# A change to a kernel

A Trainium2 kernel in raw Bass. Each change is traced through the code before it is run; then its result is given, and at the end why.

## The inputs

From the reference program:

~~~python
kernel_name = 'mk_adaln_ffn_d2_seqx_r8_b5ac9a'
~~~

The reference program's inputs, by name, type and shape:

~~~text
x: float32 [32, 32, 256]
itok_B_0_7: int32 [32]
fside_8xS_0: float32 [8, 32]
itok_B_1_198: int32 [32]
L0_cond_weights: float32 [8, 32, 32]
L0_ffn_w1: float32 [1024, 256]
L0_ffn_b1: float32 [1024]
L0_ffn_w2: float32 [256, 1024]
L0_ffn_b2: float32 [256]
L1_cond_weights: float32 [200, 32, 32]
L1_ffn_wa: float32 [256, 16]
L1_ffn_rg: float32 [16, 256, 128]
L1_ffn_rgb: float32 [16, 128]
L1_ffn_rw1: float32 [16, 256, 128]
L1_ffn_rb1: float32 [16, 128]
L1_ffn_rw2: float32 [16, 128, 256]
L1_ffn_rb2: float32 [16, 256]
L1_ffn_sg: float32 [2, 256, 128]
L1_ffn_sgb: float32 [2, 128]
L1_ffn_sw1: float32 [2, 256, 128]
L1_ffn_sb1: float32 [2, 128]
L1_ffn_sw2: float32 [2, 128, 256]
L1_ffn_sb2: float32 [2, 256]
~~~

## The kernel

This version passes the check below. Parts that the changes do not touch are left out, as marked.

~~~python
import numpy as np
import concourse.bass as bass
from concourse import mybir
from contextlib import ExitStack
P = 128
B, C, D = 32, 32, 256
NT = B * C // P
BT = P // C
KD = D // P
F1 = 1024
KF = F1 // P
E, SH, TOPK = 16, 2, 2
F = 128
N0, N1 = 8, 200
EPS_RMS, EPS_Q, QMAX = 1e-6, 1e-5, 127.0
MAGIC = 1.5 * 2.0 ** 23
REGION = P + B * C
GROUP = 2
NS = (B * C * TOPK + E * (P - 1)) // P
REST_FROM = NS
LAG_SUM = 6
POOL_SUMS = (0, 3, 6)
EARLY = 0
RING = 4
WCOLS = 3 * D
DO = 2 * D
SECOND, PLACE, ROW = D, D + 1, D + 2
def gate_at(k):
    return 2 * F * k
def up_at(k):
    return 2 * F * k + F
def adaln_moe(nc, x, idx, table0, table1, w1t, b1, w2t, b2, wa, wshared, bshared, wrouted, brouted, bdown, out):
    f32, bf16, i32, u32 = mybir.dt.float32, mybir.dt.bfloat16, mybir.dt.int32, mybir.dt.uint32
    ALU, ACT, AX = mybir.AluOpType, mybir.ActivationFunctionType, mybir.AxisListType
    ctx = ExitStack()
    with ctx:
        def sb(name, shape, dt=f32):
            return ctx.enter_context(nc.sbuf_tensor(name, shape, dt))
        def ps(name, shape, dt=f32):
            return ctx.enter_context(nc.psum_tensor(name, shape, dt))
        def sem(name):
            return ctx.enter_context(nc.semaphore(name))
        def sems(name, n):
            return [sem(f"{name}{i}") for i in range(n)]
        slot_in = nc.dram_tensor("slot_in", [E * REGION, ROW], f32).ap()
        token_out = nc.dram_tensor("token_out", [NT * P * TOPK + NS * P, D], f32).ap()
# ... lines 47 to 53 left out
        blk1 = sb("blk1", [P, NT, P])
        blkmask = sb("blkmask", [P, BT])
        x_sb = sb("x_sb", [P, NT, D])
        xb_sb = sb("xb_sb", [P, NT, D])
        x1_sb = sb("x1_sb", [P, NT, D])
        y_sb = sb("y_sb", [P, NT, ROW])
        yT_sb = sb("yT_sb", [P, KD, NT, P])
# ... lines 61 to 68 left out
        b1_sb = sb("b1_sb", [P, F1])
        b2_sb = sb("b2_sb", [P, D])
        wa_sb = sb("wa_sb", [P, KD, E])
        bdown_sb = sb("bdown_sb", [E + SH, D])
        ones_f = sb("ones_f", [P, P])
        ones_b = sb("ones_b", [P, P], bf16)
        before_b = sb("before_b", [P, P], bf16)
# ... lines 76 to 82 left out
        st = [sb(f"stats{n}", [P, 8, NT]) for n in range(2)]
# ... lines 84 to 95 left out
        top = sb("top", [P, NT, 8])
        topi = sb("topi", [P, NT, 8], u32)
        topf = sb("topf", [P, NT, TOPK])
        prob = sb("prob", [P, NT, TOPK])
        psum2 = sb("psum2", [P, NT])
        oneh = sb("oneh", [P, NT, TOPK, E])
        onep = sb("onep", [P, NT, TOPK, E])
        chosen = sb("chosen", [P, NT, E], bf16)
        comb = sb("comb", [P, NT, E + SH])
        combT = sb("combT", [E + SH, NT, P])
        eidx = sb("eidx", [P, E])
        full = sb("full", [P, NT])
        tidx = sb("tidx", [P, NS])
# ... lines 109 to 112 left out
        first = sb("first", [P, E])
# ... lines 114 to 119 left out
        before = sb("before", [P, NS])
# ... lines 121 to 134 left out
        wsh = sb("wsh", [P, SH, WCOLS])
        bsh = sb("bsh", [P, 2, SH])
        shg = sb("shg", [P, 2, 4 * P])
        shy = sb("shy", [P, SH, NT * P])
        base = x1_sb
        xr = sb("xr", [P, RING, ROW])
        dest = sb("dest", [P, NS], i32)
        xrT = sb("xrT", [P, 2, KD, P])
# ... lines 143 to 146 left out
        rr = x_sb[:, 0:RING, :]
        res = h0
        SS, AMAX, VAR, RINV, LIM, INV, SCALE, DEQ = range(8)
        S = [ps(f"S{i}", [P, 512]) for i in range(2)]
        T = [ps(f"T{i}", [P, 512]) for i in range(2)]
        M = [ps(f"M{i}", [P, 1024]) for i in range(2)]
        def T_f(i, n):
            return T[i][:, 0:n * P].rearrange("p (k m) -> p k m", m=P)
        def group(names):
            return (sem(n) for n in names.split())
        d_idx, d_x, d_w1, d_w2, d_b, d_bx, d_wa, d_wsh, d_empty, d_brow = group("d_idx d_x d_w1 d_w2 d_b d_bx d_wa d_wsh d_empty d_brow")
        d_cond0 = sems("d_cond0_", NT)
        d_cond1, d_scatter, d_out = group("d_cond1 d_scatter d_out")
        d_we, d_xr, d_rr = sems("d_we", E), sems("d_xr", RING), sems("d_rr", RING)
        d_pick = sems("d_pick", NT)
        p_const, p_pow, p_blk1, p_xb, p_own, p_sum, p_rq0 = group("p_const p_pow p_blk1 p_xb p_own p_sum p_rq0")
        v_own, v_empty, v_row, v_blk0, v_mean, v_h0, v_max0, v_var, v_scale = group(
            "v_own v_empty v_row v_blk0 v_mean v_h0 v_max0 v_var v_scale")
        v_turned, v_pre, v_max1, v_x1, v_chosen, v_second, v_comb, v_count, v_slot, v_window, v_tex = group(
            "v_turned v_pre v_max1 v_x1 v_chosen v_second v_comb v_count v_slot v_window v_tex")
        v_shy, v_base, v_xrT, v_dest, v_gub, v_yr = group("v_shy v_base v_xrT v_dest v_gub v_yr")
        v_res = sems("v_res", NT)
        a_sign, a_sq0, a_gelu, a_sq1, a_rq1, a_y, a_aff, a_shg, a_gl, a_yrT, a_rr, a_comb, a_abs, a_scaled, a_taken = group(
            "a_sign a_sq0 a_gelu a_sq1 a_rq1 a_y a_aff a_shg a_gl a_yrT a_rr a_comb a_abs a_scaled a_taken")
        t_mean, t_c0, t_turn, t_mm1, t_mm2, t_c1, t_logit, t_rank, t_tot = group(
            "t_mean t_c0 t_turn t_mm1 t_mm2 t_c1 t_logit t_rank t_tot")
        t_sh, t_base, t_xr, t_gu, t_yr, t_dn = group("t_sh t_base t_xr t_gu t_yr t_dn")
        P_ALL = 14
        HALF = NT // 2
        LAG_UP, LAG_GELU, LAG_MAX, LAG_Q1, LAG_TURN, LAG_DOWN, LAG_C1, LAG_YT, LAG_LOGIT, LAG_RANK = 1, 2, 3, 7, 8, 9, 10, 11, 12, 13
        STEPS = NT + LAG_RANK - 1
        def second_half(i):
            return range(HALF + 2 * i, HALF + 2 * i + 2) if i < 2 else ()
        def at(i, lag):
            return i - lag if 0 <= i - lag < NT else None
        turns = {}
        for i in range(STEPS):
            for kind, lag in (("q0", 0), ("q1a", LAG_TURN), ("q1b", LAG_TURN), ("y", LAG_YT)):
                if at(i, lag) is not None:
                    turns[kind, at(i, lag)] = len(turns)
        for h in range(2):
            turns["comb", h] = len(turns)
        taken = {}
        for kind, g in turns:
            by_scalar = kind == "q0"
# ... lines 192 to 195 left out
        def _(sp):
            sp.dma_start(idx_sb[:, :, :], idx.partition_broadcast(P)).then_inc(d_idx, 16)
            sp.dma_start(w1_sb, w1t.rearrange("(k p) o -> p k o", p=P)).then_inc(d_w1, 16)
            sp.wait_ge(d_cond0[HALF - 1], 16)
            sp.dma_start(w2_sb, w2t.rearrange("(k p) o -> p k o", p=P)).then_inc(d_w2, 16)
            sp.dma_start(b1_sb[:, :], b1.partition_broadcast(P)).then_inc(d_b, 16)
            sp.dma_start(wa_sb[:, :, :], wa.rearrange("(k p) e -> p k e", p=P)).then_inc(d_wa, 16)
            sp.dma_start(bdown_sb[:, :], bdown).then_inc(d_wa, 16)
            for e in range(SH):
                sp.dma_start(wsh[:, e, :], wshared[e]).then_inc(d_wsh, 16)
            sp.dma_start(bsh[:, :, :], bshared).then_inc(d_wsh, 16)
            sp.wait_ge(v_empty, 1)
            sp.wait_ge(t_c0, NT)
            sp.dma_start(slot_in.rearrange("(e p) d -> p e d", p=REGION)[0:P],
                         empty[:, :, :].to_broadcast([P, E, ROW])).then_inc(d_empty, 16)
            sp.wait_ge(a_sign, 2)
            sp.wait_ge(a_abs, 2)
            sp.dma_start(brow, brouted.partition_broadcast(P)).then_inc(d_brow, 16)
            for e in range(E):
                last = ((e + 1) * WCOLS - 1) // F1
                sp.wait_ge(a_rq1, min(last + 1, NT))
                if last >= NT:
                    sp.wait_ge(a_gelu, NT)
                if last >= NT + 2:
                    sp.wait_ge(t_turn, turns["q1b", NT - 1] + 1)
                sp.dma_start(wres[:, e, :], wrouted[e]).then_inc(d_we[e], 16)
            def load(t, s, n, row):
                if n:
                    sp.wait_ge(t_xr, t - RING + 1)
                    sp.wait_ge(v_dest, t - RING + 1)
                sp.dma_start(xr[:, s, :], slot_in[bass.ds(row, P), :]).then_inc(d_xr[s], 16)
            sp.wait_ge(d_scatter, 16 * NT * TOPK)
            sp.wait_ge(v_window, 1)
            for t in range(NS):
                if t % 8 == 0:
# ... lines 231 to 244 left out
        def _(pool):
            nc.gpsimd.iota(pidx[:, :], [[0, 1]], base=0, channel_multiplier=1).then_inc(p_const, 1)
            own = 0
            def made(ins):
                nonlocal own
                own += 1
                ins.then_inc(p_own, 1)
                pool.wait_ge(p_own, own)
# ... lines 253 to 265 left out
            def inverse_root(layer, half):
                c = slice(half * HALF, (half + 1) * HALF)
                pool.wait_ge(v_var, 2 * layer + half + 1)
                nc.gpsimd.tensor_tensor(st[layer][:, RINV, c], st[layer][:, VAR, c], halfneg[:, c], ALU.pow).then_inc(p_pow, 1)
# ... lines 270 to 281 left out
            nc.gpsimd.affine_select(out=before_b[:, :], in_=before_b[:, :], pattern=[[-1, P]], compare_op=ALU.is_ge,
                                    fill=1.0, base=0, channel_multiplier=1).then_inc(p_const, 1)
            made(nc.gpsimd.memset(lower[:, :, :], 0.0))
            nc.gpsimd.affine_select(out=lower[:, :, :], in_=lower[:, :, :], pattern=[[-1, E], [1, E]], compare_op=ALU.is_ge,
                                    fill=1.0, base=0, channel_multiplier=0).then_inc(p_const, 1)
            nc.gpsimd.iota(eidx[:, :], [[1, E]], base=0, channel_multiplier=0,
                           allow_small_or_imprecise_dtypes=True).then_inc(p_const, 1)
            nc.gpsimd.iota(tidx[:, :], [[1, NS]], base=0, channel_multiplier=0,
                           allow_small_or_imprecise_dtypes=True).then_inc(p_const, 1)
            nc.gpsimd.iota(full[:, :], [[P, NT]], base=0, channel_multiplier=0,
                           allow_small_or_imprecise_dtypes=True).then_inc(p_const, 1)
            nc.gpsimd.iota(y_sb[:, :, PLACE], [[TOPK * P, NT]], base=0, channel_multiplier=TOPK,
                           allow_small_or_imprecise_dtypes=True).then_inc(p_const, 1)
            nc.gpsimd.iota(spare[:, :], [[P, NS]], base=TOPK * P * NT, channel_multiplier=1,
                           allow_small_or_imprecise_dtypes=True).then_inc(p_const, 1)
            nc.gpsimd.iota(begin[:, :], [[REGION, E]], base=P, channel_multiplier=0,
                           allow_small_or_imprecise_dtypes=True).then_inc(p_const, 1)
            nc.gpsimd.iota(part[:, :], [[0, 1]], base=0, channel_multiplier=1,
                           allow_small_or_imprecise_dtypes=True).then_inc(p_const, 1)
            nc.gpsimd.memset(comb[:, :, E:E + SH], 1.0).then_inc(p_const, 1)
            inverse_root(1, 0)
            pool.wait_ge(d_cond1, 16 * NT)
            for g in range(NT):
                nc.gpsimd.tensor_tensor(blk1[:, g, :].rearrange("p (q c) -> p q c", q=BT),
                                        cond1[:, g, :].unsqueeze(1).to_broadcast([P, BT, C]),
                                        blkmask[:, :].unsqueeze(2).to_broadcast([P, BT, C]), ALU.mult).then_inc(p_blk1, 1)
            pool.wait_ge(d_x, 32)
            pool.wait_ge(d_bx, 16)
            for g in range(NT):
                nc.gpsimd.tensor_tensor(xb_sb[:, g, :], x_sb[:, g, :], b2_sb[:, :], ALU.add).then_inc(p_xb, 1)
            inverse_root(1, 1)
            pool.wait_ge(d_empty, 16)
            for g in range(NT):
                if g % GROUP == 0:
                    pool.wait_ge(v_slot, g // GROUP + 1)
                    pool.wait_ge(v_second, g // GROUP + 1)
                pool.wait_ge(a_y, g + 1)
                for k in range(TOPK):
                    nc.gpsimd.indirect_dma_start(slot_in, bass.IndirectOffsetOnAxis(ap=slot[:, g, k:k + 1], axis=0),
                                                 y_sb[:, g, :], None).then_inc(d_scatter, 16)
            for g in range(NT):
                nc.gpsimd.tensor_tensor(base[:, g, :], x1_sb[:, g, :], y_sb[:, g, 0:D], ALU.add).then_inc(p_sum, 1)
            def send(t, s):
                pool.wait_ge(a_rr, t + 1)
                pool.wait_ge(v_dest, t + 1)
                nc.gpsimd.indirect_dma_start(token_out, bass.IndirectOffsetOnAxis(ap=dest[:, t:t + 1], axis=0),
                                             rr[:, s, :], None).then_inc(d_rr[s], 16)
            for t in range(NS):
                send(t, t % RING)
            for n, g in enumerate(POOL_SUMS):
                pool.wait_ge(v_base, g + 1)
                pool.wait_ge(a_scaled, n + 1)
                made(nc.gpsimd.tensor_tensor(base[:, g, :], base[:, g, :], picked[:, g, 0:D], ALU.add))
                nc.gpsimd.tensor_tensor(res[:, g, :], base[:, g, :], picked[:, g, D:2 * D], ALU.add).then_inc(v_res[g], 1)
        @block.scalar
        def _(act):
            act.dma_start(x_sb[:, 0:HALF, :], x[0:HALF * P].rearrange("(g p) d -> p g d", p=P)).then_inc(d_x, 16)
            act.dma_start(x_sb[:, HALF:NT, :], x[HALF * P:].rearrange("(g p) d -> p g d", p=P)).then_inc(d_x, 16)
            act.dma_start(b2_sb[:, :], b2.partition_broadcast(P)).then_inc(d_bx, 16)
            act.wait_ge(v_empty, 2)
            act.wait_ge(d_w1, 16)
            nc.scalar.activation(w1s[:, :, :], w1_sb, ACT.Sign).then_inc(a_sign, 1)
            def abs_sum(n, w):
                nc.scalar.activation(hid[:, 2 * n:2 * n + 2, :].rearrange("p g n -> p (g n)"), w.rearrange("p k o -> p (k o)"), ACT.Abs,
                                     accum_out=wabs[:, n:n + 1]).then_inc(a_abs, 1)
            abs_sum(0, w1_sb)
            def square0(g):
                act.wait_ge(v_h0, g + 1)
                if g >= 2:
                    act.wait_ge(a_sq0, g - 1)
                nc.scalar.activation(junk0[:, g % 2, :], h0[:, g, :], ACT.Square, accum_out=st[0][:, SS, g:g + 1]).then_inc(a_sq0, 1)
# ... lines 353 to 356 left out
            for i in range(STEPS):
# ... lines 358 to 378 left out
                if (g := at(i, LAG_C1)) is not None:
                    act.wait_ge(t_c1, g + 1)
                    nc.scalar.activation(y_sb[:, g, 0:D], S[1][:, 0:D], ACT.Copy).then_inc(a_y, 1)
                if (g := at(i, LAG_LOGIT)) is not None and g % GROUP == GROUP - 1:
                    act.wait_ge(t_logit, g + 1)
                    nc.scalar.activation(aff[:, g - GROUP + 1:g + 1, :], M[1][:, 0:GROUP * E].rearrange("p (g e) -> p g e", e=E),
                                         ACT.Sigmoid).then_inc(a_aff, 1)
                if i == 0:
                    act.wait_ge(a_abs, 2)
                    nc.scalar.activation(w2s[:, :, :], w2_sb, ACT.Sign).then_inc(a_sign, 1)
            nc.scalar.activation(warm[:, 1:2], ones_f[:, 0:1], ACT.Gelu)
            act.wait_ge(d_wsh, 16 * (SH + 1))
            for n in range(2 * SH):
                act.wait_ge(t_sh, n + 1)
                if n >= 2:
                    act.wait_ge(v_shy, n - 1)
                nc.scalar.activation(shg[:, n % 2, :], M[n % 2][:, 0:4 * P], ACT.Gelu,
                                     bias=bsh[:, 0, n % SH:n % SH + 1]).then_inc(a_shg, 1)
                if n == 1:
                    for h in range(2):
                        u = turns["comb", h]
                        act.wait_ge(t_turn, u + 1)
                        nc.scalar.activation(combT[:, h * 4:(h + 1) * 4, :], T_f(u % 2, 4)[0:E + SH], ACT.Copy).then_inc(a_comb, 1)
            def gate(t, b, first):
                act.wait_ge(v_gub, t + 1)
                if not first:
                    act.wait_ge(v_yr, t - 1)
                nc.scalar.activation(gl[:, b, :], gub[:, b, 0:F], ACT.Gelu).then_inc(a_gl, 1)
            def turned(t, b, first):
                act.wait_ge(t_yr, t + 1)
                if not first:
                    act.wait_ge(t_dn, t - 1)
                nc.scalar.activation(yrT[:, b, :], M[1][:, b * 512:b * 512 + P], ACT.Copy).then_inc(a_yrT, 1)
            def rows(t, b, s, n):
                act.wait_ge(t_dn, t + 1)
                if n:
                    act.wait_ge(d_rr[s], 16 * n)
                nc.scalar.activation(rr[:, s, :], S[b][:, 0:D], ACT.Copy).then_inc(a_rr, 1)
            for i in range(NS + 3):
                if 0 <= (t := i - 3) < NS:
                    rows(t, t % 2, t % RING, t // RING)
                if 0 <= (t := i - 2) < NS:
                    turned(t, t % 2, t < 2)
                if 0 <= (t := i) < NS:
                    gate(t, t % 2, t < 2)
            act.wait_ge(v_comb, 1)
            for g in POOL_SUMS:
                act.wait_ge(d_pick[g], 16)
                for k in range(TOPK):
                    last = nc.scalar.activation(picked[:, g, k * D:(k + 1) * D], picked[:, g, k * D:(k + 1) * D], ACT.Copy,
                                                scale=prob[:, g, k:k + 1])
                last.then_inc(a_scaled, 1)
        @block.vector
        def _(dve):
            own = 0
            def then(ins):
                nonlocal own
                own += 1
                ins.then_inc(v_own, 1)
                dve.wait_ge(v_own, own)
            dve.wait_ge(p_const, 1)
            then(nc.vector.tensor_scalar(cidx[:, :], pidx[:, :], C - 1, None, ALU.bitwise_and))
            nc.vector.memset(empty[:, :, :], 0.0).then_inc(v_empty, 1)
# ... lines 442 to 450 left out
            def block0(g):
                dve.wait_ge(d_cond0[g], 16)
                nc.vector.tensor_tensor(blk0[:, g, :].rearrange("p (q c) -> p q c", q=BT),
                                        cond0[:, g, 0:C].unsqueeze(1).to_broadcast([P, BT, C]),
                                        blkmask[:, :].unsqueeze(2).to_broadcast([P, BT, C]), ALU.mult).then_inc(v_blk0, 1)
            def stats0(g):
                dve.wait_ge(t_c0, g + 1)
                nc.vector.tensor_scalar(h0[:, g, :], S[g % 2][:, 0:D], cond0[:, g, C:C + 1], None, ALU.add).then_inc(v_h0, 1)
                dve.wait_ge(v_h0, g + 1)
                nc.vector.tensor_reduce(st[0][:, AMAX, g:g + 1], h0[:, g, :], AX.X, ALU.max, apply_absolute_value=True).then_inc(v_max0, 1)
            def mean(n):
                dve.wait_ge(t_mean, n + 1)
                nc.vector.tensor_scalar(wmean[:, n:n + 1], (M[0], S[1])[n][:, n:n + 1], 1.0 / (D * F1), None, ALU.mult).then_inc(v_mean, 1)
                dve.wait_ge(v_mean, n + 1)
            def variances(layer, half, width):
                c = slice(half * HALF, (half + 1) * HALF)
                s = st[layer]
                dve.wait_ge((a_sq0, a_sq1)[layer], (half + 1) * HALF)
                nc.vector.tensor_scalar(s[:, VAR, c], s[:, SS, c], 1.0 / width, EPS_RMS, ALU.mult, ALU.add).then_inc(v_var, 1)
            def scales(layer, half, width):
                c = slice(half * HALF, (half + 1) * HALF)
                s = st[layer]
                dve.wait_ge(p_pow, 2 * layer + half + 1)
                dve.wait_ge((v_max0, v_max1)[layer], (half + 1) * HALF)
                then(nc.vector.tensor_tensor(s[:, LIM, c], s[:, AMAX, c], s[:, RINV, c], ALU.mult))
                then(nc.vector.tensor_scalar(s[:, LIM, c], s[:, LIM, c], width ** -0.5, EPS_Q, ALU.mult, ALU.max))
                then(nc.vector.reciprocal(s[:, INV, c], s[:, LIM, c]))
                then(nc.vector.tensor_scalar(s[:, INV, c], s[:, INV, c], QMAX * width ** -0.5, None, ALU.mult))
                nc.vector.tensor_tensor(s[:, SCALE, c], s[:, INV, c], s[:, RINV, c], ALU.mult).then_inc(v_scale, 1)
                then(nc.vector.tensor_scalar(s[:, DEQ, c], s[:, LIM, c], wmean[:, layer:layer + 1], 1.0 / QMAX, ALU.mult, ALU.mult))
            def turned(kind, g, dst, n, rounded):
                u = turns[kind, g]
                dve.wait_ge(t_turn, u + 1)
                if rounded:
                    nc.vector.tensor_scalar(dst, T_f(u % 2, n), -MAGIC, None, ALU.add).then_inc(v_turned, 1)
                else:
                    nc.vector.tensor_copy(dst, T_f(u % 2, n)).then_inc(v_turned, 1)
# ... lines 488 to 498 left out
            def shared(n):
                dve.wait_ge(a_shg, n + 1)
                nc.vector.scalar_tensor_tensor(shy[:, n % SH, (n // SH) * 4 * P:(n // SH + 1) * 4 * P], M[n % 2][:, 4 * P:8 * P],
                                               bsh[:, 1, n % SH:n % SH + 1], shg[:, n % 2, :], ALU.add, ALU.mult).then_inc(v_shy, 1)
            def choose(q):
                c = range(q * GROUP, (q + 1) * GROUP)
                G = slice(q * GROUP, (q + 1) * GROUP)
# ... lines 506 to 518 left out
            def slots(q):
                G = slice(q * GROUP, (q + 1) * GROUP)
                dve.wait_ge(t_rank, q + 1)
                then(nc.vector.tensor_tensor(place[:, G, :], M[1][:, 512:512 + GROUP * E].rearrange("p (g e) -> p g e", e=E),
                                             begin[:, :].unsqueeze(1).to_broadcast([P, GROUP, E]), ALU.add))
                then(nc.vector.tensor_tensor(placed[:, G, :, :], oneh[:, G, :, :],
                                             place[:, G, :].unsqueeze(2).to_broadcast([P, GROUP, TOPK, E]), ALU.mult))
                then(nc.vector.tensor_reduce(slotf[:, G, :], placed[:, G, :, :], AX.X, ALU.add))
                nc.vector.tensor_copy(slot[:, G, :], slotf[:, G, :]).then_inc(v_slot, 1)
            dve.wait_ge(d_b, 16)
            for i in range(STEPS):
# ... lines 530 to 545 left out
                if (g := at(i, LAG_UP)) is not None:
                    dve.wait_ge(t_mm1, g + 1)
                    if g >= 2:
                        dve.wait_ge(a_gelu, g - 1)
                    nc.vector.scalar_tensor_tensor(pre[:, g % 2, :], M[g % 2][:, :], st[0][:, DEQ, g:g + 1], b1_sb[:, :],
                                                   ALU.mult, ALU.add).then_inc(v_pre, 1)
                if i == 2:
                    scales(0, 1, D)
                if (g := at(i, LAG_MAX)) is not None and g % HALF == HALF - 1:
                    scales(1, g // HALF, F1)
                if (g := at(i, LAG_DOWN)) is not None:
                    dve.wait_ge(t_mm2, g + 1)
                    dve.wait_ge(p_xb, g + 1)
                    nc.vector.scalar_tensor_tensor(x1_sb[:, g, :], S[0][:, 0:D], st[1][:, DEQ, g:g + 1], xb_sb[:, g, :],
                                                   ALU.mult, ALU.add).then_inc(v_x1, 1)
                if (g := at(i, LAG_YT)) is not None:
                    turned("y", g, yT_sb[:, :, g, :], KD, False)
# ... lines 563 to 565 left out
                    slots(g // GROUP)
            then(nc.vector.tensor_tensor(psum2[:, :], top[:, :, 0], top[:, :, 1], ALU.add))
            then(nc.vector.reciprocal(psum2[:, :], psum2[:, :]))
            then(nc.vector.tensor_tensor(prob[:, :, :], top[:, :, 0:TOPK], psum2[:, :].unsqueeze(2).to_broadcast([P, NT, TOPK]), ALU.mult))
            slots(NT // GROUP - 1)
            then(nc.vector.tensor_tensor(onep[:, :, :, :], oneh[:, :, :, :], prob[:, :, :].unsqueeze(3).to_broadcast([P, NT, TOPK, E]), ALU.mult))
            nc.vector.tensor_tensor(comb[:, :, 0:E], onep[:, :, 0, :], onep[:, :, 1, :], ALU.add).then_inc(v_comb, 1)
            shared(0)
            dve.wait_ge(t_tot, 1)
            nc.vector.tensor_copy(count[:, :], S[1][:, 0:E]).then_inc(v_count, 1)
            dve.wait_ge(v_count, 1)
            nc.vector.tensor_tensor(grows[:, :], count[:, 1:E], count[:, 0:E - 1], ALU.subtract)
            then(nc.vector.tensor_tensor(more[:, :, :], count[:, :].unsqueeze(2).to_broadcast([P, E, NT]),
# ... lines 579 to 596 left out
            then(nc.vector.tensor_scalar(starts[:, :], starts[:, :], float(P), None, ALU.add))
            nc.vector.scalar_tensor_tensor(window[:, :], texf[:, :], float(REGION), starts[:, :], ALU.mult, ALU.add).then_inc(v_window, 1)
            then(nc.vector.scalar_tensor_tensor(bound[:, :], gone[:, :], part[:, :], spare[:, :], ALU.is_gt, ALU.mult))
            nc.vector.tensor_copy(tex[:, :], texf[:, :]).then_inc(v_tex, 1)
            shared(2)
            shared(3)
            def rest(g):
                dve.wait_ge(t_base, g + 1)
                dve.wait_ge(p_sum, g + 1)
                nc.vector.tensor_tensor(base[:, g, :], base[:, g, :], T[g % 2][:, 0:D], ALU.add).then_inc(v_base, 1)
            for g in range(EARLY):
                rest(g)
            def experts(t, n):
                return nc.values_load_multi_w_load_instructions(
                    tex[0:1, t:t + n], engines=[mybir.EngineType.DVE], min_val=0, max_val=E - 1,
                    skip_runtime_bounds_check_because="the routing keeps it below the number of experts")[1]
            def rows_turned(t, b, s, first):
                dve.wait_ge(t_xr, t + 1)
                if not first:
                    dve.wait_ge(t_gu, t - 1)
                nc.vector.tensor_copy(xrT[:, b, :, :], T_f(b, KD)).then_inc(v_xrT, 1)
                then(nc.vector.scalar_tensor_tensor(owner[:, s:s + 1], xr[:, s, SECOND:PLACE], texf[:, t:t + 1],
                                                    xr[:, s, PLACE:ROW], ALU.is_equal, ALU.add))
                nc.vector.tensor_tensor(dest[:, t:t + 1], owner[:, s:s + 1], bound[:, t:t + 1], ALU.max).then_inc(v_dest, 1)
            def biased(t, b, e, first):
                dve.wait_ge(t_gu, t + 1)
                if not first:
                    dve.wait_ge(a_gl, t - 1)
                nc.vector.tensor_tensor(gub[:, b, :], M[0][:, b * 512:b * 512 + 2 * F],
                                        brow[:, bass.ds(e, 1), :].rearrange("p a n -> p (a n)"), ALU.add).then_inc(v_gub, 1)
            def gated(t, b, first):
                dve.wait_ge(a_gl, t + 1)
                if not first:
                    dve.wait_ge(t_yr, t - 1)
                nc.vector.tensor_tensor(yr[:, b, :], gub[:, b, F:2 * F], gl[:, b, :], ALU.mult).then_inc(v_yr, 1)
            dve.wait_ge(d_brow, 16)
            ex = {}
            dve.wait_ge(v_tex, 1)
            for i in range(-1, NS + 1):
                if 0 <= i < NS and i % 8 == 0:
                    n = min(8, NS - i)
                    ex.update(zip(range(i, i + n), experts(i, n)))
                if 0 <= (t := i + 1) < NS:
                    rows_turned(t, t % 2, t % RING, t < 2)
                if 0 <= (t := i - 1) < NS:
                    gated(t, t % 2, t < 2)
                if 0 <= (t := i) < NS:
                    biased(t, t % 2, ex.pop(t), t < 2)
            def combine(g):
                dve.wait_ge(v_base, g + 1)
                dve.wait_ge(d_pick[g], 16)
                then(nc.vector.scalar_tensor_tensor(base[:, g, :], picked[:, g, 0:D], prob[:, g, 0:1], base[:, g, :], ALU.mult, ALU.add))
                nc.vector.scalar_tensor_tensor(res[:, g, :], picked[:, g, D:2 * D], prob[:, g, 1:2], base[:, g, :],
                                               ALU.mult, ALU.add).then_inc(v_res[g], 1)
            for g in range(EARLY, NT):
                rest(g)
# ... lines 653 to 658 left out
        def _(pe):
            def mm(o, l, r, start=True, stop=True):
                return nc.tensor.matmul(o, l, r, start=start, stop=stop)
            def turn(kind, g, blocks, rows=P):
                u = turns[kind, g]
                if u >= 2:
                    pe.wait_ge(*taken_turn[u - 2])
                for k, b in enumerate(blocks):
                    last = nc.tensor.transpose(T_f(u % 2, len(blocks))[0:rows, k, :], b, ident_f[:, :])
                last.then_inc(t_turn, 1)
            def mean(n):
                pe.wait_ge(a_abs, n + 1)
                mm((M[0], S[1])[n][:, n:n + 1], ones_f[:, :], wabs[:, n:n + 1]).then_inc(t_mean, 1)
            def condition0(g):
                pe.wait_ge(v_blk0, g + 1)
                if g >= 2:
                    pe.wait_ge(v_h0, g - 1)
                mm(S[g % 2][:, 0:D], blk0[:, g, :], x_sb[:, g, :]).then_inc(t_c0, 1)
            def rank(q):
# ... lines 678 to 681 left out
                R = M[1][:, 512:512 + GROUP * E].rearrange("p (g e) -> p g e", e=E)
# ... lines 683 to 696 left out
            for i in range(STEPS):
# ... lines 698 to 728 left out
                if (g := at(i, LAG_C1)) is not None:
                    pe.wait_ge(v_x1, g + 1)
                    pe.wait_ge(p_blk1, g + 1)
                    if g:
                        pe.wait_ge(a_y, g)
                    else:
                        pe.wait_ge(v_mean, 2)
                    mm(S[1][:, 0:D], blk1[:, g, :], x1_sb[:, g, :]).then_inc(t_c1, 1)
                if (g := at(i, LAG_YT)) is not None:
                    pe.wait_ge(a_y, g + 1)
                    turn("y", g, [y_sb[:, g, k * P:(k + 1) * P] for k in range(KD)])
                if (g := at(i, LAG_LOGIT)) is not None:
                    pe.wait_ge(*taken["y", g])
                    pe.wait_ge(v_pre, NT)
                    pe.wait_ge(d_wa, 32)
                    if g >= GROUP:
                        pe.wait_ge(a_aff, g // GROUP)
                    for k in range(KD):
                        last = mm(M[1][:, g % GROUP * E:(g % GROUP + 1) * E], yT_sb[:, k, g, :], wa_sb[:, k, :], k == 0, k == KD - 1)
                    last.then_inc(t_logit, 1)
                if (g := at(i, LAG_RANK)) is not None and g % GROUP == GROUP - 1:
                    rank(g // GROUP)
            pe.wait_ge(d_wsh, 16 * (SH + 1))
            def shared(n, gate):
                e, h = n % SH, n // SH
                if gate and n >= 2:
                    pe.wait_ge(v_shy, n - 1)
                elif gate and n == 1:
                    pe.wait_ge(v_slot, NT // GROUP)
                at_ = gate_at if gate else up_at
                for k in range(KD):
                    last = mm(M[n % 2][:, 0:4 * P] if gate else M[n % 2][:, 4 * P:8 * P], wsh[:, e, at_(k):at_(k) + F],
                              yT_sb[:, k, 4 * h:4 * h + 4, :], k == 0, k == KD - 1)
                if not gate:
                    last.then_inc(t_sh, 1)
            shared(0, True)
            rank(NT // GROUP - 1)
            pe.wait_ge(a_y, NT)
            for g in range(NT):
                last = mm(S[1][:, 0:E], ones_b[:, :], chosen[:, g, :], g == 0, g == NT - 1)
            last.then_inc(t_tot, 1)
            shared(0, False)
            shared(1, True)
            shared(1, False)
            pe.wait_ge(v_comb, 1)
            for h in range(2):
                turn("comb", h, [comb[:, 4 * h + g, :] for g in range(4)], E + SH)
            for n in range(2, 2 * SH):
                shared(n, True)
                shared(n, False)
            def rest(g):
                pe.wait_ge(v_shy, SH * (g // HALF + 1))
                if g >= 2:
                    pe.wait_ge(v_base, g - 1)
                mm(T[g % 2][:, 0:D], combT[:, g, :], bdown_sb[:, :], True, False)
                for e in range(SH):
                    last = mm(T[g % 2][:, 0:D], shy[:, e, g * P:(g + 1) * P], wsh[:, e, DO:DO + D], False, e == SH - 1)
                last.then_inc(t_base, 1)
            pe.wait_ge(a_comb, 2)
            for g in range(EARLY):
                rest(g)
            def turn_rows(t, b, s, n, first):
                pe.wait_ge(d_xr[s], 16 * (n + 1))
                if not first:
                    pe.wait_ge(v_xrT, t - 1)
                for k in range(KD):
                    last = nc.tensor.transpose(T_f(b, KD)[:, k, :], xr[:, s, k * P:(k + 1) * P], ident_f[:, :])
                last.then_inc(t_xr, 1)
            def experts(t, n):
                return nc.values_load_multi_w_load_instructions(
                    tex[0:1, t:t + n], engines=[mybir.EngineType.PE], min_val=0, max_val=E - 1,
                    skip_runtime_bounds_check_because="the routing keeps it below the number of experts")[1]
            def up(t, b, e, first):
                pe.wait_ge(v_xrT, t + 1)
                if not first:
                    pe.wait_ge(v_gub, t - 1)
                for k in range(KD):
                    last = mm(M[0][:, b * 512:b * 512 + 2 * F], xrT[:, b, k, :],
                              wres[:, bass.ds(e, 1), gate_at(k):gate_at(k) + 2 * F].rearrange("p a n -> p (a n)"), k == 0, k == KD - 1)
                last.then_inc(t_gu, 1)
            def turn_gated(t, b, first):
                pe.wait_ge(v_yr, t + 1)
                if not first:
                    pe.wait_ge(a_yrT, t - 1)
                nc.tensor.transpose(M[1][:, b * 512:b * 512 + P], yr[:, b, :], ident_f[:, :]).then_inc(t_yr, 1)
            def down(t, b, e, first):
                pe.wait_ge(a_yrT, t + 1)
                if not first:
                    pe.wait_ge(a_rr, t - 1)
                mm(S[b][:, 0:D], yrT[:, b, :], wres[:, bass.ds(e, 1), DO:DO + D].rearrange("p a n -> p (a n)")).then_inc(t_dn, 1)
            pe.wait_ge(v_base, EARLY)
            pe.wait_ge(v_tex, 1)
            for e in range(E):
                pe.wait_ge(d_we[e], 16)
            ex = {}
            turn_rows(0, 0, 0, 0, True)
            for i in range(NS + 3):
# ... lines 826 to 834 left out
                if 0 <= (t := i - 3) < NS:
                    down(t, t % 2, ex.pop(t), t < 2)
                if i == NS - 1:
                    pe.wait_ge(v_xrT, NS)
                if i >= REST_FROM:
                    rest(EARLY + i - REST_FROM)
            for g in range(EARLY + NS + 3 - REST_FROM, NT):
                rest(g)
def pack_experts(g, u, d):
    n = g.shape[0]
    gu = np.stack([w.reshape(n, KD, P, F) for w in (g, u)], axis=3)
    return np.concatenate([gu.transpose(0, 2, 1, 3, 4).reshape(n, P, 2 * KD * F), d], axis=2)
def kernel(**inputs):
# ... lines 848 to 868 left out
    args = [nc.dram_tensor(k, a.shape, mybir.dt.from_np(a.dtype), kind="ExternalInput").ap() for k, a in arrays.items()]
    out = nc.dram_tensor("out", [B * C, D], mybir.dt.float32, kind="ExternalOutput").ap()
# ... lines 871 to 874 left out
~~~

## The check

Each version is built for the chip and then run in the instruction-level simulator with its race detector on. The run must end, and the outputs must be finite and agree with the reference within bounds. A version can fail by a data race, a semaphore race, a deadlock, NaN or inf, wrong values, a read of memory that it has not written, or a refusal by the build. The simulator fills memory that was never written with NaN and refuses most reads of bytes that still belong to an earlier tile.

## Change 1, to the kernel above

~~~diff
--- before.py
+++ after.py
@@ -54,7 +54,6 @@
         blk1 = sb("blk1", [P, NT, P])
         blkmask = sb("blkmask", [P, BT])
         x_sb = sb("x_sb", [P, NT, D])
-        xb_sb = sb("xb_sb", [P, NT, D])
         x1_sb = sb("x1_sb", [P, NT, D])
         y_sb = sb("y_sb", [P, NT, ROW])
         yT_sb = sb("yT_sb", [P, KD, NT, P])
@@ -69,7 +68,8 @@
         b1_sb = sb("b1_sb", [P, F1])
         b2_sb = sb("b2_sb", [P, D])
         wa_sb = sb("wa_sb", [P, KD, E])
-        bdown_sb = sb("bdown_sb", [E + SH, D])
+        bdown_sb = sb("bdown_sb", [P, E + SH, D])
+        bshared_sum = sb("bshared_sum", [P, D])
         ones_f = sb("ones_f", [P, P])
         ones_b = sb("ones_b", [P, P], bf16)
         before_b = sb("before_b", [P, P], bf16)
@@ -99,10 +99,7 @@
         prob = sb("prob", [P, NT, TOPK])
         psum2 = sb("psum2", [P, NT])
         oneh = sb("oneh", [P, NT, TOPK, E])
-        onep = sb("onep", [P, NT, TOPK, E])
         chosen = sb("chosen", [P, NT, E], bf16)
-        comb = sb("comb", [P, NT, E + SH])
-        combT = sb("combT", [E + SH, NT, P])
         eidx = sb("eidx", [P, E])
         full = sb("full", [P, NT])
         tidx = sb("tidx", [P, NS])
@@ -154,7 +151,7 @@
             return T[i][:, 0:n * P].rearrange("p (k m) -> p k m", m=P)
         def group(names):
             return (sem(n) for n in names.split())
-        d_idx, d_x, d_w1, d_w2, d_b, d_bx, d_wa, d_wsh, d_empty, d_brow = group("d_idx d_x d_w1 d_w2 d_b d_bx d_wa d_wsh d_empty d_brow")
+        d_idx, d_x, d_w1, d_w2, d_b, d_bx, d_wa, d_wsh, d_empty, d_brow, d_bd = group("d_idx d_x d_w1 d_w2 d_b d_bx d_wa d_wsh d_empty d_brow d_bd")
         d_cond0 = sems("d_cond0_", NT)
         d_cond1, d_scatter, d_out = group("d_cond1 d_scatter d_out")
         d_we, d_xr, d_rr = sems("d_we", E), sems("d_xr", RING), sems("d_rr", RING)
@@ -162,16 +159,16 @@
         p_const, p_pow, p_blk1, p_xb, p_own, p_sum, p_rq0 = group("p_const p_pow p_blk1 p_xb p_own p_sum p_rq0")
         v_own, v_empty, v_row, v_blk0, v_mean, v_h0, v_max0, v_var, v_scale = group(
             "v_own v_empty v_row v_blk0 v_mean v_h0 v_max0 v_var v_scale")
-        v_turned, v_pre, v_max1, v_x1, v_chosen, v_second, v_comb, v_count, v_slot, v_window, v_tex = group(
-            "v_turned v_pre v_max1 v_x1 v_chosen v_second v_comb v_count v_slot v_window v_tex")
-        v_shy, v_base, v_xrT, v_dest, v_gub, v_yr = group("v_shy v_base v_xrT v_dest v_gub v_yr")
+        v_turned, v_pre, v_max1, v_x1, v_chosen, v_second, v_prob, v_count, v_slot, v_window, v_tex = group(
+            "v_turned v_pre v_max1 v_x1 v_chosen v_second v_prob v_count v_slot v_window v_tex")
+        v_shy, v_base, v_rr, v_dest, v_gub, v_yr = group("v_shy v_base v_rr v_dest v_gub v_yr")
         v_res = sems("v_res", NT)
-        a_sign, a_sq0, a_gelu, a_sq1, a_rq1, a_y, a_aff, a_shg, a_gl, a_yrT, a_rr, a_comb, a_abs, a_scaled, a_taken = group(
-            "a_sign a_sq0 a_gelu a_sq1 a_rq1 a_y a_aff a_shg a_gl a_yrT a_rr a_comb a_abs a_scaled a_taken")
+        a_sign, a_sq0, a_gelu, a_sq1, a_rq1, a_y, a_aff, a_shg, a_gl, a_yrT, a_xrT, a_abs, a_scaled, a_taken = group(
+            "a_sign a_sq0 a_gelu a_sq1 a_rq1 a_y a_aff a_shg a_gl a_yrT a_xrT a_abs a_scaled a_taken")
         t_mean, t_c0, t_turn, t_mm1, t_mm2, t_c1, t_logit, t_rank, t_tot = group(
             "t_mean t_c0 t_turn t_mm1 t_mm2 t_c1 t_logit t_rank t_tot")
         t_sh, t_base, t_xr, t_gu, t_yr, t_dn = group("t_sh t_base t_xr t_gu t_yr t_dn")
-        P_ALL = 14
+        P_ALL = 13
         HALF = NT // 2
         LAG_UP, LAG_GELU, LAG_MAX, LAG_Q1, LAG_TURN, LAG_DOWN, LAG_C1, LAG_YT, LAG_LOGIT, LAG_RANK = 1, 2, 3, 7, 8, 9, 10, 11, 12, 13
         STEPS = NT + LAG_RANK - 1
@@ -184,8 +181,6 @@
             for kind, lag in (("q0", 0), ("q1a", LAG_TURN), ("q1b", LAG_TURN), ("y", LAG_YT)):
                 if at(i, lag) is not None:
                     turns[kind, at(i, lag)] = len(turns)
-        for h in range(2):
-            turns["comb", h] = len(turns)
         taken = {}
         for kind, g in turns:
             by_scalar = kind == "q0"
@@ -200,7 +195,6 @@
             sp.dma_start(w2_sb, w2t.rearrange("(k p) o -> p k o", p=P)).then_inc(d_w2, 16)
             sp.dma_start(b1_sb[:, :], b1.partition_broadcast(P)).then_inc(d_b, 16)
             sp.dma_start(wa_sb[:, :, :], wa.rearrange("(k p) e -> p k e", p=P)).then_inc(d_wa, 16)
-            sp.dma_start(bdown_sb[:, :], bdown).then_inc(d_wa, 16)
             for e in range(SH):
                 sp.dma_start(wsh[:, e, :], wshared[e]).then_inc(d_wsh, 16)
             sp.dma_start(bsh[:, :, :], bshared).then_inc(d_wsh, 16)
@@ -211,6 +205,7 @@
             sp.wait_ge(a_sign, 2)
             sp.wait_ge(a_abs, 2)
             sp.dma_start(brow, brouted.partition_broadcast(P)).then_inc(d_brow, 16)
+            sp.dma_start(bdown_sb[:, :, :], bdown.partition_broadcast(P)).then_inc(d_bd, 16)
             for e in range(E):
                 last = ((e + 1) * WCOLS - 1) // F1
                 sp.wait_ge(a_rq1, min(last + 1, NT))
@@ -298,17 +293,16 @@
                            allow_small_or_imprecise_dtypes=True).then_inc(p_const, 1)
             nc.gpsimd.iota(part[:, :], [[0, 1]], base=0, channel_multiplier=1,
                            allow_small_or_imprecise_dtypes=True).then_inc(p_const, 1)
-            nc.gpsimd.memset(comb[:, :, E:E + SH], 1.0).then_inc(p_const, 1)
             inverse_root(1, 0)
             pool.wait_ge(d_cond1, 16 * NT)
             for g in range(NT):
                 nc.gpsimd.tensor_tensor(blk1[:, g, :].rearrange("p (q c) -> p q c", q=BT),
                                         cond1[:, g, :].unsqueeze(1).to_broadcast([P, BT, C]),
                                         blkmask[:, :].unsqueeze(2).to_broadcast([P, BT, C]), ALU.mult).then_inc(p_blk1, 1)
-            pool.wait_ge(d_x, 32)
             pool.wait_ge(d_bx, 16)
+            pool.wait_ge(t_c0, NT)
             for g in range(NT):
-                nc.gpsimd.tensor_tensor(xb_sb[:, g, :], x_sb[:, g, :], b2_sb[:, :], ALU.add).then_inc(p_xb, 1)
+                nc.gpsimd.tensor_tensor(x_sb[:, g, :], x_sb[:, g, :], b2_sb[:, :], ALU.add).then_inc(p_xb, 1)
             inverse_root(1, 1)
             pool.wait_ge(d_empty, 16)
             for g in range(NT):
@@ -319,10 +313,13 @@
                 for k in range(TOPK):
                     nc.gpsimd.indirect_dma_start(slot_in, bass.IndirectOffsetOnAxis(ap=slot[:, g, k:k + 1], axis=0),
                                                  y_sb[:, g, :], None).then_inc(d_scatter, 16)
+            pool.wait_ge(d_bd, 16)
+            made(nc.gpsimd.tensor_tensor(bshared_sum[:, :], bdown_sb[:, E, :], bdown_sb[:, E + 1, :], ALU.add))
             for g in range(NT):
-                nc.gpsimd.tensor_tensor(base[:, g, :], x1_sb[:, g, :], y_sb[:, g, 0:D], ALU.add).then_inc(p_sum, 1)
+                made(nc.gpsimd.tensor_tensor(base[:, g, :], x1_sb[:, g, :], y_sb[:, g, 0:D], ALU.add))
+                nc.gpsimd.tensor_tensor(base[:, g, :], base[:, g, :], bshared_sum[:, :], ALU.add).then_inc(p_sum, 1)
             def send(t, s):
-                pool.wait_ge(a_rr, t + 1)
+                pool.wait_ge(v_rr, t + 1)
                 pool.wait_ge(v_dest, t + 1)
                 nc.gpsimd.indirect_dma_start(token_out, bass.IndirectOffsetOnAxis(ap=dest[:, t:t + 1], axis=0),
                                              rr[:, s, :], None).then_inc(d_rr[s], 16)
@@ -394,11 +391,11 @@
                     act.wait_ge(v_shy, n - 1)
                 nc.scalar.activation(shg[:, n % 2, :], M[n % 2][:, 0:4 * P], ACT.Gelu,
                                      bias=bsh[:, 0, n % SH:n % SH + 1]).then_inc(a_shg, 1)
-                if n == 1:
-                    for h in range(2):
-                        u = turns["comb", h]
-                        act.wait_ge(t_turn, u + 1)
-                        nc.scalar.activation(combT[:, h * 4:(h + 1) * 4, :], T_f(u % 2, 4)[0:E + SH], ACT.Copy).then_inc(a_comb, 1)
+            def rows_turned(t, b, first):
+                act.wait_ge(t_xr, t + 1)
+                if not first:
+                    act.wait_ge(t_gu, t - 1)
+                nc.scalar.activation(xrT[:, b, :, :], T_f(b, KD), ACT.Copy).then_inc(a_xrT, 1)
             def gate(t, b, first):
                 act.wait_ge(v_gub, t + 1)
                 if not first:
@@ -409,19 +406,15 @@
                 if not first:
                     act.wait_ge(t_dn, t - 1)
                 nc.scalar.activation(yrT[:, b, :], M[1][:, b * 512:b * 512 + P], ACT.Copy).then_inc(a_yrT, 1)
-            def rows(t, b, s, n):
-                act.wait_ge(t_dn, t + 1)
-                if n:
-                    act.wait_ge(d_rr[s], 16 * n)
-                nc.scalar.activation(rr[:, s, :], S[b][:, 0:D], ACT.Copy).then_inc(a_rr, 1)
-            for i in range(NS + 3):
-                if 0 <= (t := i - 3) < NS:
-                    rows(t, t % 2, t % RING, t // RING)
+            rows_turned(0, 0, True)
+            for i in range(NS + 2):
+                if (t := i + 1) < NS:
+                    rows_turned(t, t % 2, t < 2)
                 if 0 <= (t := i - 2) < NS:
                     turned(t, t % 2, t < 2)
-                if 0 <= (t := i) < NS:
+                if (t := i) < NS:
                     gate(t, t % 2, t < 2)
-            act.wait_ge(v_comb, 1)
+            act.wait_ge(v_prob, 1)
             for g in POOL_SUMS:
                 act.wait_ge(d_pick[g], 16)
                 for k in range(TOPK):
@@ -556,7 +549,7 @@
                 if (g := at(i, LAG_DOWN)) is not None:
                     dve.wait_ge(t_mm2, g + 1)
                     dve.wait_ge(p_xb, g + 1)
-                    nc.vector.scalar_tensor_tensor(x1_sb[:, g, :], S[0][:, 0:D], st[1][:, DEQ, g:g + 1], xb_sb[:, g, :],
+                    nc.vector.scalar_tensor_tensor(x1_sb[:, g, :], S[0][:, 0:D], st[1][:, DEQ, g:g + 1], x_sb[:, g, :],
                                                    ALU.mult, ALU.add).then_inc(v_x1, 1)
                 if (g := at(i, LAG_YT)) is not None:
                     turned("y", g, yT_sb[:, :, g, :], KD, False)
@@ -566,10 +559,8 @@
                     slots(g // GROUP)
             then(nc.vector.tensor_tensor(psum2[:, :], top[:, :, 0], top[:, :, 1], ALU.add))
             then(nc.vector.reciprocal(psum2[:, :], psum2[:, :]))
-            then(nc.vector.tensor_tensor(prob[:, :, :], top[:, :, 0:TOPK], psum2[:, :].unsqueeze(2).to_broadcast([P, NT, TOPK]), ALU.mult))
+            nc.vector.tensor_tensor(prob[:, :, :], top[:, :, 0:TOPK], psum2[:, :].unsqueeze(2).to_broadcast([P, NT, TOPK]), ALU.mult).then_inc(v_prob, 1)
             slots(NT // GROUP - 1)
-            then(nc.vector.tensor_tensor(onep[:, :, :, :], oneh[:, :, :, :], prob[:, :, :].unsqueeze(3).to_broadcast([P, NT, TOPK, E]), ALU.mult))
-            nc.vector.tensor_tensor(comb[:, :, 0:E], onep[:, :, 0, :], onep[:, :, 1, :], ALU.add).then_inc(v_comb, 1)
             shared(0)
             dve.wait_ge(t_tot, 1)
             nc.vector.tensor_copy(count[:, :], S[1][:, 0:E]).then_inc(v_count, 1)
@@ -610,11 +601,8 @@
                 return nc.values_load_multi_w_load_instructions(
                     tex[0:1, t:t + n], engines=[mybir.EngineType.DVE], min_val=0, max_val=E - 1,
                     skip_runtime_bounds_check_because="the routing keeps it below the number of experts")[1]
-            def rows_turned(t, b, s, first):
-                dve.wait_ge(t_xr, t + 1)
-                if not first:
-                    dve.wait_ge(t_gu, t - 1)
-                nc.vector.tensor_copy(xrT[:, b, :, :], T_f(b, KD)).then_inc(v_xrT, 1)
+            def places(t, s):
+                dve.wait_ge(d_xr[s], 16 * (t // RING + 1))
                 then(nc.vector.scalar_tensor_tensor(owner[:, s:s + 1], xr[:, s, SECOND:PLACE], texf[:, t:t + 1],
                                                     xr[:, s, PLACE:ROW], ALU.is_equal, ALU.add))
                 nc.vector.tensor_tensor(dest[:, t:t + 1], owner[:, s:s + 1], bound[:, t:t + 1], ALU.max).then_inc(v_dest, 1)
@@ -629,19 +617,28 @@
                 if not first:
                     dve.wait_ge(t_yr, t - 1)
                 nc.vector.tensor_tensor(yr[:, b, :], gub[:, b, F:2 * F], gl[:, b, :], ALU.mult).then_inc(v_yr, 1)
+            def rows(t, b, s, n, e):
+                dve.wait_ge(t_dn, t + 1)
+                if n:
+                    dve.wait_ge(d_rr[s], 16 * n)
+                nc.vector.tensor_tensor(rr[:, s, :], S[b][:, 0:D], bdown_sb[:, bass.ds(e, 1), :].rearrange("p a n -> p (a n)"),
+                                        ALU.add).then_inc(v_rr, 1)
             dve.wait_ge(d_brow, 16)
+            dve.wait_ge(d_bd, 16)
             ex = {}
             dve.wait_ge(v_tex, 1)
-            for i in range(-1, NS + 1):
+            for i in range(-1, NS + 3):
                 if 0 <= i < NS and i % 8 == 0:
                     n = min(8, NS - i)
                     ex.update(zip(range(i, i + n), experts(i, n)))
                 if 0 <= (t := i + 1) < NS:
-                    rows_turned(t, t % 2, t % RING, t < 2)
+                    places(t, t % RING)
                 if 0 <= (t := i - 1) < NS:
                     gated(t, t % 2, t < 2)
                 if 0 <= (t := i) < NS:
-                    biased(t, t % 2, ex.pop(t), t < 2)
+                    biased(t, t % 2, ex[t], t < 2)
+                if 0 <= (t := i - 3) < NS:
+                    rows(t, t % 2, t % RING, t // RING, ex.pop(t))
             def combine(g):
                 dve.wait_ge(v_base, g + 1)
                 dve.wait_ge(d_pick[g], 16)
@@ -740,7 +737,7 @@
                 if (g := at(i, LAG_LOGIT)) is not None:
                     pe.wait_ge(*taken["y", g])
                     pe.wait_ge(v_pre, NT)
-                    pe.wait_ge(d_wa, 32)
+                    pe.wait_ge(d_wa, 16)
                     if g >= GROUP:
                         pe.wait_ge(a_aff, g // GROUP)
                     for k in range(KD):
@@ -770,9 +767,6 @@
             shared(0, False)
             shared(1, True)
             shared(1, False)
-            pe.wait_ge(v_comb, 1)
-            for h in range(2):
-                turn("comb", h, [comb[:, 4 * h + g, :] for g in range(4)], E + SH)
             for n in range(2, 2 * SH):
                 shared(n, True)
                 shared(n, False)
@@ -780,17 +774,15 @@
                 pe.wait_ge(v_shy, SH * (g // HALF + 1))
                 if g >= 2:
                     pe.wait_ge(v_base, g - 1)
-                mm(T[g % 2][:, 0:D], combT[:, g, :], bdown_sb[:, :], True, False)
                 for e in range(SH):
-                    last = mm(T[g % 2][:, 0:D], shy[:, e, g * P:(g + 1) * P], wsh[:, e, DO:DO + D], False, e == SH - 1)
+                    last = mm(T[g % 2][:, 0:D], shy[:, e, g * P:(g + 1) * P], wsh[:, e, DO:DO + D], e == 0, e == SH - 1)
                 last.then_inc(t_base, 1)
-            pe.wait_ge(a_comb, 2)
             for g in range(EARLY):
                 rest(g)
             def turn_rows(t, b, s, n, first):
                 pe.wait_ge(d_xr[s], 16 * (n + 1))
                 if not first:
-                    pe.wait_ge(v_xrT, t - 1)
+                    pe.wait_ge(a_xrT, t - 1)
                 for k in range(KD):
                     last = nc.tensor.transpose(T_f(b, KD)[:, k, :], xr[:, s, k * P:(k + 1) * P], ident_f[:, :])
                 last.then_inc(t_xr, 1)
@@ -799,7 +791,7 @@
                     tex[0:1, t:t + n], engines=[mybir.EngineType.PE], min_val=0, max_val=E - 1,
                     skip_runtime_bounds_check_because="the routing keeps it below the number of experts")[1]
             def up(t, b, e, first):
-                pe.wait_ge(v_xrT, t + 1)
+                pe.wait_ge(a_xrT, t + 1)
                 if not first:
                     pe.wait_ge(v_gub, t - 1)
                 for k in range(KD):
@@ -814,7 +806,7 @@
             def down(t, b, e, first):
                 pe.wait_ge(a_yrT, t + 1)
                 if not first:
-                    pe.wait_ge(a_rr, t - 1)
+                    pe.wait_ge(v_rr, t - 1)
                 mm(S[b][:, 0:D], yrT[:, b, :], wres[:, bass.ds(e, 1), DO:DO + D].rearrange("p a n -> p (a n)")).then_inc(t_dn, 1)
             pe.wait_ge(v_base, EARLY)
             pe.wait_ge(v_tex, 1)
@@ -835,7 +827,7 @@
                 if 0 <= (t := i - 3) < NS:
                     down(t, t % 2, ex.pop(t), t < 2)
                 if i == NS - 1:
-                    pe.wait_ge(v_xrT, NS)
+                    pe.wait_ge(a_xrT, NS)
                 if i >= REST_FROM:
                     rest(EARLY + i - REST_FROM)
             for g in range(EARLY + NS + 3 - REST_FROM, NT):
~~~

### Trace

1. Hunks in order.
 - Buffers: `xb_sb`, `onep`, `comb`, `combT` go; `bdown_sb` becomes `[P, E + SH, D]`; `bshared_sum` is new.
 - Semaphores: `d_bd`, `v_prob`, `v_rr`, `a_xrT` are new; `v_comb`, `v_xrT`, `a_rr`, `a_comb` go; `P_ALL` 14 to 13. The comb turns go.
 - SP: `bdown` is broadcast after `brow`, on `d_bd`.
 - Pool: comb memset removed; `x_sb + b2` in place after `t_c0`; shared bias added into `base`; `send` waits `v_rr`.
 - Act: comb copies out; `rows_turned` in (T to `xrT`); `rows` out.
 - DVE: x1 reads `x_sb`; `prob` increments `v_prob`; `places` replaces `rows_turned`; `rows` adds `bdown_sb[e]`; the loop runs to `NS + 3`.
 - PE: `d_wa` 16; comb turn and comb matmul out; waits `v_xrT` become `a_xrT`, and `a_rr` becomes `v_rr`.

2. Space. `bdown_sb` grows from 1024 to 18432 bytes per partition and `bshared_sum` adds 1024. Removed: 8192 + 1024 + 576 + 4096 = 13888. Net growth is 4544 bytes. Several buffers are left out, so the total cannot be formed.

3. Constants and counts. The removed memset was one `p_const` increment, so 13 matches. `d_wa` had two DMAs and now has one, hence 16. `d_bd` has one DMA; Pool and DVE both wait for 16 before reading.

4. In-place `x_sb`. Does Pool overwrite x while `condition0` still reads it? `pool.wait_ge(t_c0, NT)` stands before the loop, and all eight matmuls increment `t_c0`. Those matmuls also consumed the loaded x. DVE reads `x_sb[:, g, :]` after `p_xb >= g + 1`. The alias `rr = x_sb[:, 0:RING, :]` is written by DVE far later, past many `v_own` waits on later DVE instructions. Pool's wait creates no cycle: the second-half matmuls run in the first pipeline steps, and x1 for g=0 comes at step 9.

5. Arithmetic. Previously the sum held prob·bdown[e] for both choices plus bdown[E] and bdown[E+1]. Now `rows` adds bdown[e] before prob multiplies the picked row, and Pool adds the two shared rows to `base`. The second add waits through `made`. `rest` starts accumulation at `e == 0`, so stale T contents are overwritten. The values agree.

6. `prob` without a DVE wait. `combine` reads it much later, past many `v_own` waits on later DVE instructions. The Trainium skill gives VectorE a strict FIFO queue, and warns that a directly following read can be stale; here dozens of instructions and completion waits intervene. Act waits `v_prob`.

7. Deadlock in the tile loop, NS = (2048 + 2032)//128 = 31. Act trip i does `rows_turned(i+1)`, `turned(i-2)`, `gate(i)`. For i = 10: `rows_turned(11)` needs `t_xr` 12 and `t_gu` 10, that is up(9). `gate(10)` needs biased(10), which needs up(10), which needs `a_xrT` 11 from Act trip 9. DVE trip 10 ends with rows(7), needing down(7), which needs turned(7) from Act trip 9. down(7) waits `v_rr` 6, rows(5), from DVE trip 8. All point backwards. At the end, DVE trip 33 runs rows(30), needing down(30) in PE trip 33. In that trip `rest(2)` waits `v_base` 1 after down(30) was issued, so DVE can reach rest(0). No cycle.

8. xr ring. `places` waits `d_xr[s]` at 16·(t//4+1); the next load of the slot waits `t_xr` and `v_dest`, so both readers are covered and the count cannot be met early.

9. T banks. turn_rows(0) and (1) write T without a first wait. The former `a_comb` wait is gone, but the last two turns are now y6 and y7, and PE waited `taken["y", g]` for all g at the logits. rest(0) follows `pe.wait_ge(a_xrT, NS)`. Both close.

10. S banks. down(t) waits `v_rr` t-1, so rows(t-2) has read the bank. Before that, S[1] was read by `count`, and `v_tex` follows it.

11. M banks, where a DVE-produced wait was swapped for an Act-produced one. Each M holds 1024 fp32, two 2 KiB banks. DVE order is `v_tex` increment, then `shared(2)`, `shared(3)`, then the tile loop. `shared(2)` reads `M[n % 2][:, 4 * P:8 * P]`, that is M[0] columns 512..1023, the second bank. up(1) writes `M[0][:, b * 512:b * 512 + 2 * F]` with b = 1: columns 512..767, the same bank.

12. Question: what orders up(1) after that read? `first` is `t < 2`, so up(1) skips `v_gub`. It waits `a_xrT` 2. Act's rows_turned(1) waits only `t_xr` 2, being first too. `t_xr` 2 comes from PE turn_rows(1), which waits `d_xr[1]`; load(1) has n = 0, and SP waits `d_scatter` and `v_window`, both ahead of `shared(2)`.

13. Other routes. PE waits `v_tex` 1, incremented before `shared(2)`; `v_base` 0 is empty; the `d_we` loads depend on earlier phases. Act's last Gelu (n = 3) waits `v_shy` 2, shared(0) and shared(1) only; PE's shared(3) gate waits `v_shy` 2 as well. Nothing printed demands `v_shy` 3 before `rest(4)`. Before the change, `v_xrT` 1 came from DVE behind `shared(3)` and supplied this order.

14. Left-out PE lines at the loop head number nine: the register load, turn_rows, up and turn_gated fill them naturally. The SP loop lines are partly hidden. An unseen `v_shy` wait is not assumed. up(0) is fine: its bank was read by Act's Gelu, ahead of `a_xrT` in Act's FIFO. turn_gated(1) on M[1] waits `v_yr`, a DVE count behind `shared(3)`.

15. Weighing. The arithmetic, counts and queue progress hold. The open fault is PE's up(1) write of M[0]'s second bank against DVE's `shared(2)` read, the same bank and quadrants, with no ordering path. A race detector should report it on any schedule; the forecast is a data race.

Verdict before the run: it fails with a data race (chance of passing: 10 in 100).

### Result

The version failed with a data race.

~~~text
PsumBankConflict: PSUM bank conflict (core 0): PE WRITE(M0) and the earlier DVE READ(M0) both use PSUM bank 5, partitions 0-31, and nothing orders them: the earlier instruction is DVE instruction #186 and engine PE is only synchronized with DVE instructions through #185.
Prior Instruction I-1620 : DVE TensorScalarPtr wait:S[a_shg]>=3 out=[dt.float32@shy_set+512:[[2048, 128], [1, 512]]] in=[dt.float32@M0_set+512:[[1024, 128], [1, 512]], dt.float32@bsh_set+2:[[4, 128], [1, 1]], dt.float32@shg_set:[[1024, 128], [1, 512]]] op0=AluOpType.add reverse0=False op1=AluOpType.mult reverse1=False apply_transpose=False is_tensor_scalar_addr=False is_scalar_tensor_tensor=True is_tensor_tensor_scan=False negate_second_output=False  update:S[v_shy]++1
Current Instruction I-2906 :  PE Matmult out=[dt.float32@M0_set+512:[[1024, 128], [1, 256]]] in=[dt.float32@arena_set:R[PE_tmp_2904][[12288, 128], [1, 256]], dt.float32@xrT_set+256:[[512, 128], [1, 128]]] start_tensor_calc=True stop_tensor_calc=False tile_size=(128, 128) tile_position=(0, 0) 
~~~

## Trying a fix

Steps 12, 13 and 15 found this. PE Matmult I-2906, `M0_set+512`, is `up(1)`; I-1620, DVE #186 waiting `a_shg` 3, is `shared(2)`; PE's knowledge stops at #185. PE needs `v_shy` at `2 * SH` before `up`; waiting once ahead of the tile loop covers both M tiles.

~~~diff
--- before.py
+++ after.py
@@ -810,4 +810,5 @@
                 mm(S[b][:, 0:D], yrT[:, b, :], wres[:, bass.ds(e, 1), DO:DO + D].rearrange("p a n -> p (a n)")).then_inc(t_dn, 1)
             pe.wait_ge(v_base, EARLY)
+            pe.wait_ge(v_shy, 2 * SH)
             pe.wait_ge(v_tex, 1)
             for e in range(E):
~~~

The fourth `v_shy` increment follows every shared read of both M tiles, so `up(1)` is ordered behind `shared(2)`. No cycle arises: PE has already issued all eight half products, Act's last shared Gelu needs only `v_shy` 2, and DVE reaches `shared(3)` before its tile loop. The count of four is the semaphore's maximum and no space is added. The remaining risk is a later fault, likely around left-out lines, that this early stop hid. Chance of passing: 85 in 100.

The patched version passed the check.

The run confirms that the one added wait orders the pair and that no second fault showed; the patched version was not run on a chip. It cures the fault and leaves the change whole. It gives up an overlap: `turn_rows(0, 0, 0, 0, True)` and `up(0)`, which write other banks, now also wait for `shared(3)`. A wait for `v_shy` at `SH + 1` inside `up`, for `t == 1` alone, would hold back less; that form was not run.

## Why change 1 failed

Two engines' accesses to one PSUM bank and quadrant need a semaphore path between them; the checker demands it. Before the change `v_xrT`, incremented by DVE behind both shared reads, gave `up` that path. The Trainium skill's PSUM page says a TensorE write meeting a VectorE read there raises a collision and returns wrong data. A chip is exposed if the two overlap in time. It is also exposed if `up(1)` comes first, since it overwrites columns 512 to 767, which `shared(2)` still has to read.

The trace in hindsight. The trace's forecast was right. Steps 11 to 13 decided it and hold: same bank, `first` skipping the waits, and no route demanding `v_shy` 3 before `up(1)`.

Step 14 left open whether hidden PE and SP lines held a `v_shy` wait; the message settles that none of them ordered the pair. The passing run bears out the progress argument of step 7 with the new wait in place.

To carry over. When a copy moves from one engine to another and its semaphore moves with it, list every earlier access on the old engine that the old wait also ordered, especially on first trips that skip the ring waits.
